# A change to a kernel

A Trainium2 kernel in raw Bass. Each change is traced through the code before it is run; then its result is given, and at the end why.

## The inputs

From the reference program:

~~~python
kernel_name = 'mk_flamingo_gated_d1_seqx_r8_9b323c'
~~~

The reference program's inputs, by name, type and shape:

~~~text
x: float32 [32, 64, 128]
ctx_1024: float32 [32, 64, 128]
mask_BxS2_bk0: bool [32, 64]
g_xattn: float32 [1]
g_ffn: float32 [1]
L0_xattn_g1: float32 [128]
L0_xattn_b1: float32 [128]
L0_xattn_g2: float32 [128]
L0_xattn_b2: float32 [128]
L0_xattn_Wq: float32 [128, 1024]
L0_xattn_Wkv: float32 [128, 2048]
L0_xattn_Wout: float32 [1024, 128]
L0_ffn_gate_w: float32 [8, 128]
L0_ffn_wi_gate: float32 [8, 512, 128]
L0_ffn_wi_up: float32 [8, 512, 128]
L0_ffn_wo: float32 [8, 128, 512]
~~~

## The kernel

This version passes the check below. Parts that the changes do not touch are left out, as marked.

~~~python
from contextlib import ExitStack
import concourse.bass as bass
from concourse import mybir
F32 = mybir.dt.float32
F32R = mybir.dt.float32r
BF16 = mybir.dt.bfloat16
U32 = mybir.dt.uint32
I32 = mybir.dt.int32
U8 = mybir.dt.uint8
ALU = mybir.AluOpType
ACT = mybir.ActivationFunctionType
AX_X = mybir.AxisListType.X
P = 128
B, S, D = 32, 64, 128
HEADS, DH = 16, 64
EPS = 1e-5
E, F = 8, 512
TOP_K = 2
N = B * S
CAP = max(int(N / E * 1.25), 1)
ROWS = TOP_K * CAP
# ... lines 22 to 24 left out
GB = 4
NG = B // GB
HALVES = 2 * GB
PAIRS = 4
GT = GB * S
TC = GT // P
ROW = D + 1
EMPTY = float(1 << 22)
FC = F // P
# ... lines 34 to 39 stand in the diff
    with ExitStack() as ctx:
        def sb(name, shape, dt=F32, scope=ctx):
            return scope.enter_context(nc.sbuf_tensor(name, shape, dt))
        def bank(name):
            return ctx.enter_context(nc.psum_tensor(name, [P, 512], F32))
        def sem(name):
            return ctx.enter_context(nc.semaphore(name))
        x_flat = x.rearrange("b s d -> (b s) d")
# ... lines 48 to 52 left out
        before = sb("before", [P, P], BF16)
# ... lines 54 to 60 left out
        minus_half = sb("minus_half", [P, GB])
# ... lines 62 to 68 left out
        A = sb("A", [P, 2, HEADS, D], F32R)
        Bw = sb("Bw", [P, 2, HEADS, D], F32R)
        tok = sb("tok", [P, 2, GB, D])
        X = sb("X", [P, 2, 2, GB, D], F32R)
        XT = sb("XT", [P, 2, 2, GB, P], F32R)
        stats = sb("stats", [P, GB, 6])
        moments = sb("moments", [P, GB, 2])
        var_adj = sb("var_adj", [P, GB])
        rstd = sb("rstd", [P, GB])
        mask_u8 = sb("mask_u8", [1, 2, GT], U8)
        mask_g = sb("mask_g", [1, 2, GB, S], BF16)
# ... lines 80 to 107 left out
        ratio1 = sb("ratio1", [P, TC])
        wts = sb("wts", [P, TC, TOP_K])
        wts_g = sb("wts_g", [P, TC, TOP_K])
# ... lines 111 to 116 stand in the diff
            gate_sb = sb("gate_sb", [E, D], F32, first)
            w_t = sb("w_t", [P, 3 * HEADS // 2, P], F32, first)
        with ExitStack() as second:
            px = sb("px", [P, 2, 2, GB, HEADS, S], F32R, second)
            q = sb("q", [P, 2, 2, GB, HEADS, S], F32R, second)
        with ExitStack() as third:
            hid = sb("hid", [P, TOP_K, 2, FC, CAP], F32R, third)
            hid_full = sb("hid_full", [P, 4, CAP], F32, third)
            yet = sb("yet", [P, ROWS], F32, third)
            ye = sb("ye", [P, 2, SC, D], F32, third)
            silu = sb("silu", [P, 2, CAP], F32, third)
            xe_t = sb("xe_t", [P, 2, 2, SC * P], F32R, third)
            xe = sb("xe", [P, 2, SC, ROW], F32, third)
            ewt = sb("ewt", [P, 2, 3, 2, FC, P], F32R, third)
            ew = sb("ew", [P, 2, 3, FC, P], F32, third)
            x1_all = sb("x1_all", [P, NT, D], F32, third)
        with ExitStack() as fourth:
            y_pick = sb("y_pick", [P, TOP_K, NT, D], F32, fourth)
            part = sb("part", [P, NT, D], F32, fourth)
# ... lines 136 to 138 left out
        tr_bank = bank("tr")
        px_bank = bank("pxb")
        q_bank = [bank("q0"), bank("q1")]
# ... lines 142 to 150 stand in the diff
        empty_ready, slots_empty = sem("empty_ready"), sem("slots_empty")
        const_step, consts = sem("const_step"), sem("consts")
        gate_copied, tanh_done = sem("gate_copied"), sem("tanh_done")
        wt_done, wt_copied = sem("wt_done"), sem("wt_copied")
        ab_done, ab_hi, ab_lo = sem("ab_done"), sem("ab_hi"), sem("ab_lo")
# ... lines 156 to 159 left out
        xt_done, xt_hi, xt_lo = sem("xt_done"), sem("xt_hi"), sem("xt_lo")
        q_done, q_hi, q_lo = sem("q_done"), sem("q_hi"), sem("q_lo")
# ... lines 162 to 165 left out
        px_done, px_hi, px_lo = sem("px_done"), sem("px_hi"), sem("px_lo")
# ... lines 167 to 172 left out
        slot_done = sem("slot_done")
# ... lines 174 to 177 left out
        turned, turned_hi, turned_lo, rows_done = sem("turned"), sem("turned_hi"), sem("turned_lo"), sem("rows_done")
# ... lines 179 to 203 left out
        TURN_AFTER = {0: 0, 1: 1, 2: 2, 5: 3, 6: 4}
        TURN_BANK = (tr_bank, r_bank, tr_bank, r_bank, tr_bank)
# ... lines 206 to 211 stand in the diff
        def turned_into(part, p, j):
            if j < 3:
                return flat(ewt[:, p, j, part])
            return xe_t[:, p, part, 0:512] if j == 3 else xe_t[:, p, part, 512:ROWS]
        def turn_bank(e, j):
            if isinstance(e, int) and e == 0:
                return (sc_bank[0], sc_bank[1], q_bank[0], r_bank, tr_bank)[j]
            return TURN_BANK[j]
        LAST = NG * HALVES
        block = ctx.enter_context(nc.Block())
        @block.sync
        def _(sp):
            def load_tok(n, p):
                sp.dma_start(tok[0:S, p], ctx_in[n * GB:(n + 1) * GB].rearrange("b s d -> s b d")).then_inc(in_tok[p], 16)
                sp.dma_start(tok[S:P, p], x[n * GB:(n + 1) * GB].rearrange("b s d -> s b d")).then_inc(in_tok[p], 16)
                sp.dma_start(mask_u8[:, p], mask[n * GB:(n + 1) * GB].rearrange("b s -> (b s)").unsqueeze(0)
                             ).then_inc(in_tok[p], 16)
            def load_resid(n, p):
                sp.dma_start(x1[:, p], x_flat[n * GT:(n + 1) * GT, :].rearrange("(c p) d -> p c d", p=P)
# ... lines 231 to 233 left out
            sp.dma_start(wkv_sb[:, 0:HEADS * DH], Wkv[:, 0:HEADS * DH]).then_inc(in_k, 16)
            for j, g in enumerate((g1, b1)):
                sp.dma_start(affine[0:S, j], g.partition_broadcast(S)).then_inc(in_affine, 16)
            for j, g in enumerate((g2, b2)):
                sp.dma_start(affine[S:P, j], g.partition_broadcast(S)).then_inc(in_affine, 16)
            sp.dma_start(wkv_sb[:, HEADS * DH:], Wkv[:, HEADS * DH:]).then_inc(in_v, 16)
# ... lines 240 to 253 left out
            def store_x1(n, p):
                sp.wait_ge(x1_done, n + 1)
                sp.dma_start(x1_tokens[n * GT:(n + 1) * GT, :].rearrange("(c p) d -> p c d", p=P), x1[:, p]
# ... lines 257 to 276 left out
            def load_inputs(e, p):
                sp.dma_start(xe[:, p], x_slots[bass.ds(e * ROWS, ROWS), :].rearrange("(c p) d -> p c d", p=P)
                             ).then_inc(in_xe[p], 16)
            sp.wait_ge(s_done, LAST)
# ... lines 281 to 311 left out
        def _(pool):
# ... lines 313 to 329 left out
            const(pool.memset(var_scale[S:P], 1.0 + EPS))
            const(pool.memset(var_eps[S:P], EPS * EPS))
# ... lines 332 to 350 left out
            def ln_rstd(n):
                pool.wait_ge(stats_step, n * 2 * GB + 2 * GB)
# ... lines 353 to 357 left out
            def ln_gain(n, p):
                pool.wait_ge(normed_done, n + 1)
                pool.tensor_tensor(tok[:, p], tok[:, p], affine[:, 0:1, :].broadcast_to((P, GB, D)),
                                   ALU.mult).then_inc(scaled_done, 1)
            def ln_shift(n, p):
                pool.wait_ge(scaled_done, n + 1)
                pool.tensor_tensor(tok[:, p], tok[:, p], affine[:, 1:2, :].broadcast_to((P, GB, D)),
# ... lines 365 to 381 left out
            def token_rstd(n):
                pool.wait_ge(t_stats_step, n * 2 * TC + 2 * TC)
                apart(pool)
                pool.tensor_scalar(t_var[:], t_moments[:, :, 1], EPS, None, ALU.add).then_inc(t_rstd_step, 1)
                pool.wait_ge(t_rstd_step, n * 2 + 1)
                pool.tensor_tensor(t_rstd[:], t_var[:], minus_half[:, 0:TC], ALU.pow).then_inc(t_rstd_step, 1)
            def number_tokens(n, p):
                pool.wait_ge(xn_free, n + 1)
                apart(pool)
                pool.tensor_copy(xn[:, p, :, D], token_f[:, bass.ds(n * TC, TC)]).then_inc(xn_done, 1)
            def count_tokens(n):
                pool.wait_ge(pos_done, n + 1)
                for c in range(TC):
                    pool.tensor_tensor(counts[:], counts[:], onehot[:, TOP_K * c:TOP_K * (c + 1), :].rearrange(
                        "p k e -> p (k e)"), ALU.add).then_inc(counts_step, 1)
                    pool.wait_ge(counts_step, n * TC + c + 2)
                pool.wait_ge(wts_done, n + 1)
                apart(pool)
                pool.tensor_copy(wts_all[:, bass.ds(n * TC, TC), :], wts_g[:]).then_inc(wts_kept, 1)
            def scatter(n, p, k):
                if k == 0:
                    pool.wait_ge(slot_done, n + 1)
                    apart(pool)
                for c in range(TC):
                    i = TOP_K * c + k
                    pool.indirect_dma_start(x_slots, bass.IndirectOffsetOnAxis(slot[:, p, i:i + 1], 0),
                                            xn[:, p, c], None, bounds_check=SLOTS - 1, oob_is_err=False
                                            ).then_inc(scattered[p], 16)
            def group(g, p, y, tail, ln, more):
                for i in range(HALVES):
                    normalise(g * HALVES + i, i)
                    if tail and i == 0:
                        token_rstd(g - 2)
                        number_tokens(g - 2, p)
                    if ln and i == 1:
                        ln_rstd(g + 2)
                    if more and i == 2:
# ... lines 419 to 422 left out
                        ln_shift(g + 2, p)
                    if tail and i == 5:
# ... lines 425 to 441 stand in the diff
                                   ALU.subtract).then_inc(hid_lo[0], 1)
            def send_rows(e, p, c):
                pool.indirect_dma_start(y_tokens, bass.IndirectOffsetOnAxis(row_i[:, p, c:c + 1], 0),
                                        ye[:, p, c], None, bounds_check=TOP_K * N - 1, oob_is_err=False
# ... lines 446 to 450 left out
            def expert(e, p, number):
                first = isinstance(e, int) and e == 0
                if not first:
                    if not (isinstance(e, int) and e == 1):
# ... lines 455 to 458 left out
                if not first:
# ... lines 460 to 474 left out
        def _(act):
            def copy_wt(k):
                act.wait_ge(wt_done, k + 1)
                act.copy(flat(w_t[:, 4 * k:4 * k + 4]), setup_banks[k][:]).then_inc(wt_copied, 1)
# ... lines 479 to 481 left out
            def X_round(n, p):
                if not (isinstance(n, int) and n < 2):
                    act.wait_ge(px_done, (n - 1) * HALVES)
                act.wait_ge(tok_done, n + 1)
                act.copy(X[:, p, 0], tok[:, p]).then_inc(X_hi, 1)
            def ab_round(k):
# ... lines 488 to 499 stand in the diff
            act.dma_start(gains[:, 0:1], g_xattn.partition_broadcast(P)).then_inc(in_small, 16)
            act.dma_start(gains[:, 1:2], g_ffn.partition_broadcast(P)).then_inc(in_small, 16)
            for k in range(4):
                ab_round(k)
            copy_wt(4)
# ... lines 505 to 515 stand in the diff
            def softmax(u, i, early):
                r = i % 2
                act.wait_ge(max_done, u + 1)
                if not early:
# ... lines 520 to 524 left out
            def probs_round(v, i, early):
                act.wait_ge(tr_done, v + 1)
                if not early:
                    act.wait_ge(px_done, v - 1)
                act.copy(probs_t[:, i % 2, 0], tr_bank[:]).then_inc(tr_hi, 1)
            def px_round(v, p, i):
                b, hf = divmod(i, 2)
                act.wait_ge(px_done, v + 1)
                act.copy(flat(px[:, p, 0, b, 8 * hf:8 * hf + 8]), px_bank[:]).then_inc(px_hi, 1)
            def copy_y(n):
                act.wait_ge(y_done, n + 1)
                act.copy(flat(yt[:]), y_bank[:, 0:GT]).then_inc(y_copied, 1)
            def copy_xnt(n):
                act.wait_ge(xnt_done, n + 1)
                act.copy(flat(xn_t[:]), r_bank[:, 0:GT]).then_inc(xnt_copied, 1)
# ... lines 540 to 542 left out
            def group(g, p, y, tail, ln, more):
                start = isinstance(g, int) and g == 0
                for i in range(HALVES):
                    u = g * HALVES + i
                    softmax(u, i, start and i < 2)
                    if ln and i == 7:
# ... lines 549 to 554 stand in the diff
                        px_round(u - 2, p if i >= 2 else 1 - p, (i - 2) % HALVES)
                    if not (start and i < 1):
                        probs_round(u - 1, (i - 1) % 2, start and i < 3)
                    if tail and i == 2:
# ... lines 559 to 579 stand in the diff
            turn_round(0, 0, 4)
            def hid_round(e, u):
                k, f = divmod(u, FC)
                act.wait_ge(hid_done, e * UNITS + u + 1)
                act.copy(hid[:, k, 0, f], hid_full[:, u % 4]).then_inc(hid_hi, 1)
            def copy_yet(e, k):
                act.wait_ge(yet_done, e * TOP_K + k + 1)
                act.copy(yet[:, k * CAP:(k + 1) * CAP], Y_BANK[k][:, 0:CAP]).then_inc(yet_copied, 1)
            def expert(e, p, number):
                first = isinstance(e, int) and e == 0
                for u in range(UNITS):
                    act.wait_ge(gu_done, e * UNITS + u + 1)
                    act.activation(silu[:, u % 2], sc_bank[u % 2][:, 0:CAP], ACT.Silu).then_inc(silu_done, 1)
                    if not (first and u == 0):
# ... lines 594 to 597 left out
                    if u == 2 and not first:
# ... lines 599 to 601 left out
                    if number is not None and u in TURN_AFTER:
                        turn_round(e + 1, 1 - p, TURN_AFTER[u])
# ... lines 604 to 607 left out
            for r in range(4):
                act.wait_ge(picked[r], 16 * TOP_K)
                for c in range(4 * r, 4 * r + 4):
                    act.activation(scaled[:, c], y_pick[:, 1, c], ACT.Copy, scale=wts_all[:, c, 1:2]
                                   ).then_inc(scaled2_done, 1)
        @block.tensor
        def _(pe):
            def product(o, w, v, n, start=True, stop=True, **kw):
                for t, (a, b) in enumerate(((0, 0), (0, 1), (1, 0))):
                    mm = pe.matmul(o, w(a), v(b), start=start and t == 0, stop=stop and t == 2, **kw)
                return mm
            def transpose_w(k):
                for j in range(4):
                    c = 4 * k + j
                    src = wq_sb[:, c * P:(c + 1) * P] if c < 8 else wkv_sb[:, (c - 8) * P:(c - 7) * P]
                    mm = pe.transpose(setup_banks[k][:, j * P:(j + 1) * P], src, ident[:])
                mm.then_inc(wt_done, 1)
            def transpose_tok(n, p, dst):
                pe.wait_ge(tok_done, n + 1)
                for b in range(GB):
                    mm = pe.transpose(dst[:, b * P:(b + 1) * P], tok[:, p, b], ident[:])
                mm.then_inc(xt_done, 1)
            def combine_weights(k):
                for j in range(4):
                    h = 8 * (k % 4 // 2) + 2 * j + k % 2
                    rows = slice(DH * (h % 2), DH * (h % 2) + DH)
                    if k < 4:
# ... lines 635 to 647 stand in the diff
            pe.wait_ge(in_q, 16)
            transpose_w(0)
            transpose_w(1)
# ... lines 651 to 654 left out
            for k in range(4):
                combine_weights(k)
# ... lines 657 to 660 left out
            pe.transpose(y_bank[:, 0:E], gate_sb[:], ident[0:E, 0:E]).then_inc(gate_done, 1)
            transpose_tok(0, 0, r_bank)
            pe.wait_ge(in_wout, 16)
# ... lines 664 to 679 stand in the diff
                    pe.wait_ge(mask_ready, g + 1)
                if i < 2:
                    pe.wait_ge(q_lo, g * 8 + 4 * i + 4)
                if not early:
                    pe.wait_ge(exp_done, (u - 1) * PAIRS)
                s = sc_bank[i % 2][:].rearrange("p (j k) -> p j k", j=PAIRS)
                pe.matmul(s[:, :, 0:S], ones[0:1, :], mask_g[:, p, b:b + 1].broadcast_to((1, PAIRS, S)),
                          start=True, stop=False, skip_group_check=True)
                for j in range(PAIRS):
                    h = 2 * (PAIRS * hf + j)
                    mm = product(s[:, j], lambda a: flat(q[:, p, a, b, h:h + 2]), lambda c: XT[:, p, c, b], P,
                                 start=False, stop=j == PAIRS - 1, skip_group_check=True)
                mm.then_inc(s_done, 1)
            def transpose_probs(v, i, early):
                pe.wait_ge(norm_done, v + 1)
                if not early:
                    pe.wait_ge(tr_lo, v)
                for j in range(PAIRS):
                    mm = pe.transpose(tr_bank[:, j * P:(j + 1) * P], probs[:, i % 2, j], ident[:])
                mm.then_inc(tr_done, 1)
            def mix(v, p, i, early):
                pe.wait_ge(tr_lo, v + 1)
                if i == 0:
                    pe.wait_ge(X_lo, 1 if early else mix_group[0] + 1)
                if not early:
                    pe.wait_ge(px_lo, v)
                product(px_bank[:], lambda a: X[:, p, a, i // 2], lambda b: probs_t[:, i % 2, b], 512
# ... lines 707 to 714 stand in the diff
                                 start=h == 0, stop=h == HEADS - 1)
                if h1 == HEADS:
                    mm.then_inc(y_done, 1)
            def transpose_y(n):
                pe.wait_ge(y_copied, n + 2)
                for c in range(TC):
                    mm = pe.transpose(r_bank[:, c * P:(c + 1) * P], yt[:, c], ident[:])
                mm.then_inc(yt_done, 1)
            def transpose_xn(n, p):
                pe.wait_ge(xn_done, n * (TC + 1) + TC + 1)
                for c in range(TC):
                    mm = pe.transpose(r_bank[:, c * P:(c + 1) * P], xn[:, p, c, 0:D], ident[:])
                mm.then_inc(xnt_done, 1)
            def route_logits(n):
                pe.wait_ge(xnt_copied, n + 1)
                for c in range(TC):
                    mm = pe.matmul(r_bank[:, c * E:(c + 1) * E], xn_t[:, c], gate_t[:], start=True, stop=True)
                mm.then_inc(logits_done, 1)
            def positions(n):
                pe.wait_ge(onehot_done, n + 1)
                pe.wait_ge(counts_step, n * TC + 1)
                for c in range(TC):
                    o = r_bank[:, 64 + c * TOP_K * E:64 + (c + 1) * TOP_K * E]
                    hot = [flat(onehot[:, TOP_K * a:TOP_K * (a + 1)]) for a in range(c + 1)]
                    pe.matmul(o, before[:], hot[c], start=True, stop=False)
                    for a in range(c):
                        pe.matmul(o, ones[:], hot[a], start=False, stop=False)
                    mm = pe.matmul(o, ones[:], counts[:], start=False, stop=True)
                mm.then_inc(pos_done, 1)
            def group(g, p, y, tail, ln, more):
                start = isinstance(g, int) and g == 0
                for i in range(HALVES):
                    u = g * HALVES + i
                    mix_group[0] = g
                    scores(g, p, u, i, start and i < 2)
                    if ln and i == 7:
                        if tail:
                            pe.wait_ge(slot_done, g - 1)
                        transpose_tok(g + 2, p, r_bank)
                    if more:
# ... lines 755 to 760 stand in the diff
                        transpose_y(g - 2)
                    if tail and i == 2:
                        transpose_xn(g - 2, p)
                    if tail and i == 3:
# ... lines 765 to 785 stand in the diff
                        pe.wait_ge(turned_lo, e * TURNS + max(j - 1, 0))
                    elif not (isinstance(e, int) and e == 1):
                        pe.wait_ge(ye_copied, (e - 2) * 2 + j - 2)
                    else:
                        pe.wait_ge(turned_lo, e * TURNS + j - 1)
                if j == 0:
                    pe.wait_ge(in_ew[p], number * 48)
                if j == 3:
                    pe.wait_ge(in_xe[p], number * 16)
                chunks = (ew[:, p, j, c] for c in range(FC)) if j < 3 else (
                    xe[:, p, c, 0:D] for c in range((j - 3) * 4, min(SC, (j - 2) * 4)))
# ... lines 797 to 808 stand in the diff
            turn(0, 0, 3, 1)
            turn(0, 0, 4, 1)
            def gate_up(e, p, u):
                k, f = divmod(u, FC)
                if not (isinstance(e, int) and e == 0 and u < 2):
                    pe.wait_ge(hid_done, e * UNITS + u - 1)
                for j, b in enumerate((sc_bank[u % 2], q_bank[u % 2])):
                    mm = product(b[:, 0:CAP], lambda a: ewt[:, p, j, a, f],
                                 lambda c: xe_t[:, p, c, k * CAP:(k + 1) * CAP], CAP)
                mm.then_inc(gu_done, 1)
            def down(e, p, k, f):
                pe.wait_ge(hid_lo[k], e * FC + f + 1)
                if f == 0 and not (isinstance(e, int) and e == 0):
                    pe.wait_ge(yet_copied, e * TOP_K + k - 1)
                mm = product(Y_BANK[k][:, 0:CAP], lambda a: ewt[:, p, 2, a, f], lambda b: hid[:, k, b, f], CAP,
                             start=f == 0, stop=f == FC - 1)
                if f == FC - 1:
                    mm.then_inc(yet_done, 1)
            def turn_back(e, piece, last=False):
# ... lines 828 to 831 left out
                for c in range(4 * piece, min(SC, 4 * piece + 4)):
                    mm = pe.transpose(BACK_BANK[piece][:, c % 4 * P:(c % 4 + 1) * P], yet[:, c * P:(c + 1) * P],
                                      ident[:])
                mm.then_inc(ye_done, 1)
            def expert(e, p, number):
                first = isinstance(e, int) and e == 0
                pe.wait_ge(turned_lo, e * TURNS + TURNS)
                for u in range(UNITS):
# ... lines 840 to 842 left out
                    elif not first:
                        down(e - 1, 1 - p, 1, FC - 2 + u)
                    if number is not None and u in TURN_AFTER:
                        turn(e + 1, 1 - p, TURN_AFTER[u], number)
                    if u in (3, 4) and not first:
# ... lines 848 to 854 left out
        def _(dve):
            def ln_stats(n, p, loads):
                dve.wait_ge(in_tok[p], loads * 48)
                for b in range(GB):
                    dve.bn_stats(stats[:, b], tok[:, p, b]).then_inc(stats_step, 1)
                dve.wait_ge(stats_step, n * 2 * GB + GB)
                if not isinstance(n, int):
                    apart(dve)
                for b in range(GB):
                    dve.bn_aggr(moments[:, b], stats[:, b]).then_inc(stats_step, 1)
            def ln_normalise(n, p):
                dve.wait_ge(rstd_step, n * 2 + 2)
                for b in range(GB):
# ... lines 868 to 870 left out
            def rest(out_lo, full, hi, wait_for, value, done, scale=None):
                dve.wait_ge(wait_for, value)
                if scale is None:
                    dve.tensor_tensor(out_lo, full, hi.bitcast(F32), ALU.subtract).then_inc(done, 1)
                else:
                    dve.scalar_tensor_tensor(out_lo, full, scale, hi.bitcast(F32), ALU.mult, ALU.subtract
                                             ).then_inc(done, 1)
            def xt_rest(n, p, src):
                rest(flat(XT[:, p, 1]), src[:], flat(XT[:, p, 0]), xt_hi, n + 1, xt_lo)
            def group_mask(n, p):
                dve.tensor_scalar(mask_g[:, p].rearrange("a b s -> a (b s)"), mask_u8[:, p], MASKED, MASKED,
                                  ALU.mult, ALU.subtract).then_inc(mask_ready, 1)
            def q_rest(n, p, k):
# ... lines 884 to 897 stand in the diff
            ln_normalise(0, 0)
            for k in range(4):
                ab_rest(k)
# ... lines 901 to 914 stand in the diff
                dve.wait_ge(s_done, u + 1)
                if not early:
# ... lines 917 to 922 left out
            def px_rest(v, p, i):
                b, hf = divmod(i, 2)
                rest(flat(px[:, p, 1, b, 8 * hf:8 * hf + 8]), px_bank[:], flat(px[:, p, 0, b, 8 * hf:8 * hf + 8]),
                     px_hi, v + 1, px_lo)
            def probs_rest(v, i):
                rest(probs_t[:, i % 2, 1], tr_bank[:], probs_t[:, i % 2, 0], tr_hi, v + 1, tr_lo)
            def residual(n, p, nh):
                dve.wait_ge(yt_done, n + 1)
                dve.wait_ge(in_resid[p], nh * 16 + 16)
                dve.scalar_tensor_tensor(flat(x1[:, p]), r_bank[:, 0:GT], tanhs[:, 0:1], flat(x1[:, p]),
                                         ALU.mult, ALU.add).then_inc(x1_done, 1)
                dve.wait_ge(x1_done, n + 1)
                for c in range(TC):
                    dve.bn_stats(t_stats[:, c], x1[:, p, c]).then_inc(t_stats_step, 1)
                dve.wait_ge(t_stats_step, n * 2 * TC + TC)
                apart(dve)
                for c in range(TC):
                    dve.bn_aggr(t_moments[:, c], t_stats[:, c]).then_inc(t_stats_step, 1)
            def token_norm(n, p):
                dve.wait_ge(t_rstd_step, n * 2 + 2)
                dve.wait_ge(xn_free, n + 1)
                for c in range(TC):
                    dve.tensor_scalar(xn[:, p, c, 0:D], x1[:, p, c], t_moments[:, c, 0:1], t_rstd[:, c:c + 1],
                                      ALU.subtract, ALU.mult).then_inc(xn_done, 1)
            ROUTE = 6
            def route(n):
                done = [0]
                def step(*several):
                    for ins in several:
                        ins.then_inc(route_step, 1)
                        done[0] += 1
                    dve.wait_ge(route_step, n * ROUTE + done[0])
                dve.wait_ge(logits_done, n + 1)
                step(dve.tensor_copy(flat(logits[:]), r_bank[:, 0:TC * E]))
                apart(dve)
                step(*(dve.max(top[:, c], logits[:, c]) for c in range(TC)))
                dve.tensor_tensor(gap[:], top[:, :, 1], top[:, :, 0], ALU.subtract).then_inc(gap_done, 1)
                step(*(dve.max_index(top_i[:, c], top[:, c], logits[:, c]) for c in range(TC)))
                step(dve.tensor_copy(choice[:].rearrange("p (c k) -> p c k", k=TOP_K), top_i[:, :, 0:TOP_K]))
                dve.wait_ge(counts_step, n * TC + 1)
                dve.tensor_tensor(onehot[:], iota_e[:].unsqueeze(1).broadcast_to((P, TC * TOP_K, E)),
                                  choice[:].unsqueeze(2).broadcast_to((P, TC * TOP_K, E)), ALU.is_equal
                                  ).then_inc(onehot_done, 1)
                assert done[0] == ROUTE
            PLACE = 9
            def place(n, p):
                done = [0]
                def step(*several):
                    for ins in several:
                        ins.then_inc(place_step, 1)
                        done[0] += 1
                    dve.wait_ge(place_step, n * PLACE + done[0])
                dve.wait_ge(ratio_done, n + 1)
                dve.wait_ge(pos_done, n + 1)
                step(dve.tensor_tensor(placed[:], r_bank[:, 64:64 + TC * TOP_K * E].rearrange(
                         "p (c e) -> p c e", e=E), onehot[:], ALU.mult),
                     dve.tensor_scalar(ratio1[:], ratio[:], 1.0, None, ALU.add),
                     dve.scalar_tensor_tensor(base[:], choice[:], float(ROWS), k_offset[:], ALU.mult, ALU.add))
                step(dve.tensor_reduce(pos[:], placed[:], AX_X, ALU.add),
                     dve.reciprocal(wts[:, :, 0], ratio1[:]))
                step(dve.tensor_tensor(base_k[:], base[:], pos[:], ALU.add),
                     dve.tensor_scalar(valid[:], pos[:], float(CAP), None, ALU.is_lt),
                     dve.tensor_tensor(wts[:, :, 1], ratio[:], wts[:, :, 0], ALU.mult))
                step(dve.scalar_tensor_tensor(moved[:], base_k[:], float(-SLOTS), valid[:], ALU.add, ALU.mult))
                dve.tensor_scalar(slot[:, p], moved[:], float(SLOTS), None, ALU.add).then_inc(slot_done, 1)
                dve.wait_ge(wts_kept, n + 1)
                dve.tensor_scalar(wts_g[:], wts[:], tanhs[:, 1:2], None, ALU.mult).then_inc(wts_done, 1)
                assert done[0] == PLACE
# ... lines 991 to 993 left out
            def group(g, p, y, tail, ln, more):
                start = isinstance(g, int) and g == 0
                gh = g // 2 if isinstance(g, int) else half[0]
                for i in range(HALVES):
                    u = g * HALVES + i
                    row_recip(u, i)
                    if ln and i == 7:
# ... lines 1001 to 1006 stand in the diff
                        row_max(u + 1, i + 1, start and i < 1)
                    if not (start and i < 1):
                        probs_rest(u - 1, i - 1)
                    if tail and i == 0:
# ... lines 1011 to 1016 stand in the diff
                        group_mask(g + 1, 1 - p)
                    if tail and i == 3:
                        route(g - 2)
                    if ln and i == 2:
                        ln_normalise(g + 2, p)
                    if tail and i == 5:
                        place(g - 2, p)
# ... lines 1024 to 1026 left out
            with dve.Fori(1, NG // 2 - 1) as it:
                half[0] = it
                group(it * 2, 0, True, True, True, True)
# ... lines 1030 to 1050 stand in the diff
            turn_rest(0, 0, 4)
            def hidden_rest(e, f):
                rest(hid[:, 1, 1, f], hid_full[:, f], hid[:, 1, 0, f], hid_hi, e * UNITS + FC + f + 1, hid_lo[1])
            def copy_rows(e, p, piece):
                dve.wait_ge(ye_done, e * 2 + piece + 1)
                dst = flat(ye[:, p, 4 * piece:min(SC, 4 * piece + 4)])
                dve.tensor_copy(dst, BACK_BANK[piece][:, 0:dst.shape[1]]).then_inc(ye_copied, 1)
            def expert(e, p, number):
                first = isinstance(e, int) and e == 0
                for u in range(UNITS):
# ... lines 1061 to 1063 left out
                    dve.tensor_tensor(hid_full[:, u % 4], silu[:, u % 2], q_bank[u % 2][:, 0:CAP], ALU.mult
                                      ).then_inc(hid_done, 1)
                    if u == 0 and not first:
# ... lines 1067 to 1069 left out
                    if u == 3 and not first and not (isinstance(e, int) and e == 1):
                        dve.wait_ge(ye_free, e - 1)
                    if u in (3, 4) and not first:
                        copy_rows(e - 1, 1 - p, u - 3)
                    if number is not None and u in TURN_AFTER:
                        turn_rest(e + 1, 1 - p, TURN_AFTER[u])
                if not first:
                    dve.wait_ge(ye_free, e)
                dve.tensor_tensor(row_i[:, p], xe[:, p, :, D], row_offset[:], ALU.add).then_inc(rows_done, 1)
# ... lines 1079 to 1094 left out
def kernel(**inputs):
    import numpy as _np
    import concourse.bacc as _bacc
    from concourse import mybir as _mybir
    from concourse.bass_utils import run_bass_kernel_spmd as _run
    nc = _bacc.Bacc("TRN2", target_bir_lowering=False, num_devices=1)
    arrays, args = {}, []
    for name in _INS:
        a = _np.ascontiguousarray(inputs[name])
        arrays[f"in_{name}_dram"] = a
        args.append(nc.dram_tensor(f"in_{name}_dram", a.shape, _mybir.dt.from_np(a.dtype), kind="ExternalInput").ap())
# ... lines 1106 to 1109 left out
~~~

## The check

Each version is built for the chip and then run in the instruction-level simulator with its race detector on. The run must end, and the outputs must be finite and agree with the reference within bounds. A version can fail by a data race, a semaphore race, a deadlock, NaN or inf, wrong values, a read of memory that it has not written, or a refusal by the build. The simulator fills memory that was never written with NaN and refuses most reads of bytes that still belong to an earlier tile.

## Change 1, to the kernel above

~~~diff
--- before.py
+++ after.py
@@ -34,6 +34,7 @@
 SC = ROWS // P
 NT = N // P
 HEADS_OF_SLOT = {2: (0, 3), 3: (3, 6), 4: (6, 9), 5: (9, 12), 6: (12, 14), 7: (14, 16)}
+HEADS_OF_SLOT_LAST = {2: (0, 4), 3: (4, 8), 4: (8, 12), 5: (12, 16)}
 assert ROWS % P == 0 and CAP <= 512 and NG % 2 == 0
 def flamingo_block(nc, x, ctx_in, mask, g_xattn, g_ffn, g1, b1, g2, b2, Wq, Wkv, Wout,
                    gate_w, wi_gate, wi_up, wo, out):
@@ -111,6 +112,7 @@
         wts_all = sb("wts_all", [P, NT, TOP_K])
         row_i = sb("row_i", [P, 2, SC], U32)
         with ExitStack() as first:
+            sb("px_of_parity_0", [P, 2, GB, HEADS, S], F32R, first)
             wq_sb = sb("wq_sb", [P, HEADS * DH], F32, first)
             wkv_sb = sb("wkv_sb", [P, 2 * HEADS * DH], F32, first)
             wout_sb = sb("wout_sb", [P, HEADS // 2, D], F32, first)
@@ -142,9 +144,6 @@
         y_bank = bank("yb")
         r_bank = bank("rb")
         setup_banks = [sc_bank[0], sc_bank[1], tr_bank, px_bank, q_bank[0], q_bank[1]]
-        SETUP_ORDER = (("queries", 0), ("queries", 1), ("output weights", 4), ("output weights", 5),
-                       ("queries", 2), ("queries", 3), ("output weights", 6), ("output weights", 7),
-                       ("queries", 4), ("queries", 5), ("queries", 6), ("queries", 7))
         in_q, in_k, in_v, in_wout, in_affine, in_small = sem("in_q"), sem("in_k"), sem("in_v"), sem("in_wout"), sem("in_affine"), sem("in_small")
         in_tok = [sem("in_tok0"), sem("in_tok1")]
         in_resid = [sem("in_resid0"), sem("in_resid1")]
@@ -206,6 +205,12 @@
         BACK_BANK = (r_bank, tr_bank)
         Y_BANK = (px_bank, y_bank)
         UNITS = TOP_K * FC
+        def query_bank(n, k):
+            if isinstance(n, int) and n == 0:
+                return (q_bank[0], q_bank[1], tr_bank, px_bank)[k % 4]
+            return q_bank[k % 2]
+        def weight_bank(k):
+            return setup_banks[k] if k < 4 else (y_bank, r_bank)[k % 2]
         def flat(ap):
             names = "abcdef"[:ap.ndim - 1]
             return ap.rearrange(f"p {' '.join(names)} -> p ({' '.join(names)})")
@@ -425,17 +430,22 @@
                         count_tokens(g - 2)
                     if tail and i == 6:
                         scatter(g - 2, p, 0)
+                    if not more and i == 6:
+                        token_rstd(g - 1)
+                        number_tokens(g - 1, 1 - p)
                     if tail and i == 7:
                         scatter(g - 2, p, 1)
                 if y and not tail:
                     pool.wait_ge(slots_empty, 32)
             schedule(pool, group)
-            for n in (NG - 2, NG - 1):
-                token_rstd(n)
-                number_tokens(n, n % 2)
-                count_tokens(n)
-                scatter(n, n % 2, 0)
-                scatter(n, n % 2, 1)
+            count_tokens(NG - 2)
+            scatter(NG - 2, 0, 0)
+            token_rstd(NG - 1)
+            number_tokens(NG - 1, 1)
+            scatter(NG - 2, 0, 1)
+            count_tokens(NG - 1)
+            scatter(NG - 1, 1, 0)
+            scatter(NG - 1, 1, 1)
             def hidden_rest(e, f):
                 pool.wait_ge(hid_hi, e * UNITS + f + 1)
                 pool.tensor_tensor(hid[:, 0, 1, f], hid_full[:, f], hid[:, 0, 0, f].bitcast(F32),
@@ -488,12 +498,12 @@
                 act.wait_ge(ab_done, k + 1)
                 h0 = 8 * (k % 4 // 2) + k % 2
                 dst = (A if k < 4 else Bw)[:, 0, h0:h0 + 7:2]
-                act.activation(dst, setup_banks[k % 4][:].rearrange("p (h d) -> p h d", h=4), ACT.Copy,
+                act.activation(dst, weight_bank(k)[:].rearrange("p (h d) -> p h d", h=4), ACT.Copy,
                                scale=SCALE if k < 4 else 1.0).then_inc(ab_hi, 1)
             def q_round(n, p, k):
                 act.wait_ge(q_done, n * 8 + k + 1)
                 act.copy(q[:, p, 0, :, 2 * k:2 * k + 2, :].rearrange("p b h s -> p h b s"),
-                         q_bank[k % 2][:].rearrange("p (h b s) -> p h b s", h=2, b=GB)).then_inc(q_hi, 1)
+                         query_bank(n, k)[:].rearrange("p (h b s) -> p h b s", h=2, b=GB)).then_inc(q_hi, 1)
             for k in range(4):
                 copy_wt(k)
             act.dma_start(gate_sb[:], gate_w).then_inc(in_small, 16)
@@ -505,11 +515,8 @@
             copy_wt(5)
             X_round(0, 0)
             xt_round(0, 0, r_bank)
-            for what, k in SETUP_ORDER:
-                if what == "queries":
-                    q_round(0, 0, k)
-                else:
-                    ab_round(k)
+            for k in range(8):
+                q_round(0, 0, k)
             xt_round(1, 1, y_bank)
             act.wait_ge(in_small, 48)
             act.activation(tanhs[:], gains[:], ACT.Tanh).then_inc(tanh_done, 1)
@@ -549,6 +556,8 @@
                         xt_round(g + 2, p, r_bank)
                     if more:
                         q_round(g + 1, 1 - p, i)
+                    if start and i < 4:
+                        ab_round(4 + i)
                     if more and i == 1:
                         X_round(g + 1, 1 - p)
                     if not (start and i < 2):
@@ -559,21 +568,22 @@
                         copy_xnt(g - 2)
                     if tail and i == 4:
                         gate_ratio(g - 2)
-                    if y and i == 7:
+                    if y and i == (7 if more else 5):
                         copy_y(g - 1)
             schedule(act, group)
-            px_round(LAST - 2, 1, HALVES - 2)
-            probs_round(LAST - 1, 1, False)
-            px_round(LAST - 1, 1, HALVES - 1)
             def turn_round(e, p, j):
                 act.wait_ge(turned, e * TURNS + j + 1)
                 dst = turned_into(0, p, j)
                 act.copy(dst, turn_bank(e, j)[:, 0:dst.shape[1]]).then_inc(turned_hi, 1)
+            px_round(LAST - 2, 1, HALVES - 2)
+            probs_round(LAST - 1, 1, False)
             copy_xnt(NG - 2)
+            px_round(LAST - 1, 1, HALVES - 1)
+            turn_round(0, 0, 0)
             gate_ratio(NG - 2)
+            turn_round(0, 0, 1)
             copy_y(NG - 1)
-            for j in range(3):
-                turn_round(0, 0, j)
+            turn_round(0, 0, 2)
             copy_xnt(NG - 1)
             gate_ratio(NG - 1)
             turn_round(0, 0, 3)
@@ -635,13 +645,15 @@
                         lhs, rhs = w_t[rows, h // 2], w_t[rows, 8 + h // 2]
                     else:
                         lhs, rhs = w_t[rows, 16 + h // 2], wout_sb[rows, h // 2]
-                    mm = pe.matmul(setup_banks[k % 4][:, j * P:(j + 1) * P], lhs, rhs, start=True, stop=True)
+                    mm = pe.matmul(weight_bank(k)[:, j * P:(j + 1) * P], lhs, rhs, start=True, stop=True)
                 mm.then_inc(ab_done, 1)
-            def project(n, p, k, fresh=False):
-                if not fresh:
+            def project(n, p, k):
+                if not (isinstance(n, int) and n == 0):
                     pe.wait_ge(q_lo, n * 8 + k - 1)
+                elif k >= 4:
+                    pe.wait_ge(q_lo, k - 3)
                 for h in (2 * k, 2 * k + 1):
-                    mm = product(q_bank[k % 2][:, (h % 2) * GT:(h % 2 + 1) * GT], lambda a: A[:, a, h],
+                    mm = product(query_bank(n, k)[:, (h % 2) * GT:(h % 2 + 1) * GT], lambda a: A[:, a, h],
                                  lambda b: XT[:, p, b, :, S:P], GT)
                 mm.then_inc(q_done, 1)
             pe.wait_ge(const_step, 4)
@@ -664,16 +676,11 @@
             pe.wait_ge(wt_copied, 6)
             pe.wait_ge(ab_lo, 4)
             pe.wait_ge(xt_lo, 1)
-            for what, k in SETUP_ORDER:
-                if what == "queries":
-                    project(0, 0, k, fresh=k < 2)
-                else:
-                    pe.wait_ge(ab_lo, k - 3)
-                    combine_weights(k)
+            for k in range(8):
+                project(0, 0, k)
             pe.wait_ge(gate_copied, 1)
             transpose_tok(1, 1, y_bank)
             pe.wait_ge(consts, 1)
-            pe.wait_ge(ab_lo, 8)
             def scores(g, p, u, i, early):
                 b, hf = divmod(i, 2)
                 if i == 0:
@@ -707,8 +714,10 @@
                         ).then_inc(px_done, 1)
             mix_group = [0]
             def out_heads(n, p, h0, h1):
+                early = isinstance(n, int) and n == NG - 1 and h1 <= HEADS // 2
+                if h0 == 0 or (h0 == HEADS // 2 and not early):
+                    pe.wait_ge(px_lo, n * HALVES + HALVES - early)
                 if h0 == 0:
-                    pe.wait_ge(px_lo, n * HALVES + HALVES)
                     pe.wait_ge(y_copied, n + 1)
                 for h in range(h0, h1):
                     mm = product(y_bank[:, 0:GT], lambda a: Bw[:, a, h], lambda b: px[:, p, b, :, h], GT,
@@ -755,6 +764,9 @@
                         if i == 0:
                             pe.wait_ge(xt_lo, g + 2)
                         project(g + 1, 1 - p, i)
+                    if start and i < 4:
+                        pe.wait_ge(xt_lo, 2) if i < 2 else pe.wait_ge(ab_lo, 3 + i)
+                        combine_weights(4 + i)
                     if tail and i == 0:
                         if isinstance(g, int) and g == NG - 1:
                             pass
@@ -765,21 +777,17 @@
                         route_logits(g - 2)
                     if tail and i == 5:
                         positions(g - 2)
-                    if y and i >= 2:
-                        out_heads(g - 1, 1 - p, *HEADS_OF_SLOT[i])
+                    heads = HEADS_OF_SLOT if more else HEADS_OF_SLOT_LAST
+                    if y and i in heads:
+                        out_heads(g - 1, 1 - p, *heads[i])
+                    if not more and i == 6:
+                        pe.wait_ge(slot_done, g - 1)
+                        transpose_y(g - 1)
                     if not (start and i < 2):
                         mix(u - 2, p if i >= 2 else 1 - p, (i - 2) % HALVES, start and i == 2)
                     if not (start and i < 1):
                         transpose_probs(u - 1, i - 1, start and i == 1)
             schedule(pe, group)
-            transpose_y(NG - 2)
-            mix(LAST - 2, 1, HALVES - 2, False)
-            transpose_probs(LAST - 1, 1, False)
-            transpose_xn(NG - 2, 0)
-            mix(LAST - 1, 1, HALVES - 1, False)
-            route_logits(NG - 2)
-            out_heads(NG - 1, 1, 0, HEADS)
-            positions(NG - 2)
             def turn(e, p, j, number):
                 if not (isinstance(e, int) and e == 0):
                     if j < 3:
@@ -797,12 +805,21 @@
                 for c, chunk in enumerate(chunks):
                     mm = pe.transpose(turn_bank(e, j)[:, c * P:(c + 1) * P], chunk, ident[:])
                 mm.then_inc(turned, 1)
+            mix(LAST - 2, 1, HALVES - 2, False)
+            transpose_probs(LAST - 1, 1, False)
+            transpose_xn(NG - 2, 0)
+            out_heads(NG - 1, 1, 0, HEADS // 2)
+            mix(LAST - 1, 1, HALVES - 1, False)
+            route_logits(NG - 2)
             turn(0, 0, 0, 1)
+            out_heads(NG - 1, 1, HEADS // 2, 3 * HEADS // 4)
+            positions(NG - 2)
+            turn(0, 0, 1, 1)
+            out_heads(NG - 1, 1, 3 * HEADS // 4, HEADS)
+            turn(0, 0, 2, 1)
             pe.wait_ge(slot_done, NG - 1)
             transpose_y(NG - 1)
-            turn(0, 0, 1, 1)
             transpose_xn(NG - 1, 1)
-            turn(0, 0, 2, 1)
             route_logits(NG - 1)
             positions(NG - 1)
             pe.wait_ge(slot_done, NG)
@@ -884,14 +901,14 @@
                 dve.wait_ge(q_hi, n * 8 + k + 1)
                 for h in (2 * k, 2 * k + 1):
                     ins = dve.tensor_tensor(q[:, p, 1, :, h, :],
-                                            q_bank[k % 2][:, (h % 2) * GT:(h % 2 + 1) * GT].rearrange(
+                                            query_bank(n, k)[:, (h % 2) * GT:(h % 2 + 1) * GT].rearrange(
                                                 "p (b s) -> p b s", b=GB),
                                             q[:, p, 0, :, h, :].bitcast(F32), ALU.subtract)
                 ins.then_inc(q_lo, 1)
             def ab_rest(k):
                 dst = A if k < 4 else Bw
                 h0 = 8 * (k % 4 // 2) + k % 2
-                rest(dst[:, 1, h0:h0 + 7:2], setup_banks[k % 4][:].rearrange("p (h d) -> p h d", h=4),
+                rest(dst[:, 1, h0:h0 + 7:2], weight_bank(k)[:].rearrange("p (h d) -> p h d", h=4),
                      dst[:, 0, h0:h0 + 7:2], ab_hi, k + 1, ab_lo, SCALE if k < 4 else None)
             ln_stats(0, 0, 1)
             group_mask(0, 0)
@@ -901,14 +918,11 @@
             dve.wait_ge(gate_done, 1)
             dve.tensor_copy(gate_t[:], y_bank[:, 0:E]).then_inc(gate_copied, 1)
             xt_rest(0, 0, r_bank)
-            for what, k in SETUP_ORDER:
-                if what == "queries":
-                    q_rest(0, 0, k)
-                else:
-                    ab_rest(k)
-                if (what, k) == ("queries", 1):
+            for k in range(8):
+                q_rest(0, 0, k)
+                if k == 1:
                     ln_stats(1, 1, 1)
-                if (what, k) == ("queries", 3):
+                if k == 3:
                     ln_normalise(1, 1)
             xt_rest(1, 1, y_bank)
             def row_max(u, i, early):
@@ -1001,6 +1015,8 @@
                         xt_rest(g + 2, p, r_bank)
                     if more:
                         q_rest(g + 1, 1 - p, i)
+                    if start and i < 4:
+                        ab_rest(4 + i)
                     if not (start and i < 2):
                         px_rest(u - 2, p if i >= 2 else 1 - p, (i - 2) % HALVES)
                     if not (not more and i == 7):
@@ -1011,6 +1027,10 @@
                         residual(g - 2, p, gh - 1)
                     if tail and i == 1:
                         token_norm(g - 2, p)
+                    if not more and i == 6:
+                        residual(g - 1, 1 - p, NG // 2 - 1)
+                    if not more and i == 7:
+                        token_norm(g - 1, 1 - p)
                     if ln and i == 1:
                         ln_stats(g + 2, p, gh + 2)
                     if more and i == 3:
@@ -1030,21 +1050,19 @@
                 group(it * 2 + 1, 1, True, True, True, True)
             group(NG - 2, 0, True, True, False, True)
             group(NG - 1, 1, True, True, False, False)
-            residual(NG - 2, 0, NG // 2 - 1)
-            px_rest(LAST - 2, 1, HALVES - 2)
-            probs_rest(LAST - 1, 1)
-            token_norm(NG - 2, 0)
-            px_rest(LAST - 1, 1, HALVES - 1)
-            route(NG - 2)
-            place(NG - 2, 0)
             def turn_rest(e, p, j):
                 dst, hi = turned_into(1, p, j), turned_into(0, p, j)
                 rest(dst, turn_bank(e, j)[:, 0:dst.shape[1]], hi, turned_hi, e * TURNS + j + 1, turned_lo)
+            px_rest(LAST - 2, 1, HALVES - 2)
+            probs_rest(LAST - 1, 1)
+            px_rest(LAST - 1, 1, HALVES - 1)
+            route(NG - 2)
             turn_rest(0, 0, 0)
+            place(NG - 2, 0)
+            turn_rest(0, 0, 1)
             residual(NG - 1, 1, NG // 2 - 1)
-            turn_rest(0, 0, 1)
+            turn_rest(0, 0, 2)
             token_norm(NG - 1, 1)
-            turn_rest(0, 0, 2)
             route(NG - 1)
             place(NG - 1, 1)
             turn_rest(0, 0, 3)
~~~

### Trace

1. Hunks in order.
   - `HEADS_OF_SLOT_LAST` gives four heads per slot in slots 2 to 5.
   - `px_of_parity_0` is a placeholder at the head of scope `first` (SBUF).
   - `SETUP_ORDER` goes; `query_bank` and `weight_bank` replace fixed bank choices.
   - Pool: the tail work of group NG-2 is partly moved into slot 6 of the last group.
   - ACT, PE, DVE: setup runs `project` 0 to 7 in sequence, and weights 4 to 7 move into slots 0 to 3 of group 0.
   - PE: `project` and `out_heads` get new waits (`q_lo`, `px_lo`).
   - Last group: `copy_y` at slot 5, `transpose_y`, `residual`, `token_rstd` at slot 6, `token_norm` at slot 7.
   - Epilogue: `turn(0, 0, 0..2)` is interleaved with pieces of `out_heads(NG - 1, ...)`; ACT and DVE are reordered to match.

2. Space in `first`: wq 4096 + wkv 8192 + wout 8·128·4 = 4096 + gate 512 + w_t 24·128·4 = 12288, total 29184 bytes. The placeholder is 2·4·16·64·4 = 32768, so the scope reaches 61952. Scope `second` holds px (65536) and q (65536), so the maximum does not grow. px[:, 0] covers 0 to 32768 and px[:, 1] covers 32768 to 65536, relative to the scope base. The weights now lie under px[:, 1] and clear of q, which starts at 65536.

3. Are `w_t` and `wout_sb` overwritten before `combine_weights(4..7)` in group 0? Group 0 writes px parity 0 only. Parity 1 is first written by `px_round` for v = 8, after `act.wait_ge(px_done, v + 1)`, that is 9. PE issues mix 8 long after combine 7, and the Trainium skill (TensorE page) states that matmuls complete in program order. That suspicion closes.

4. Query banks for n = 0: q0, q1, tr, px, then again. `elif k >= 4: pe.wait_ge(q_lo, k - 3)` needs q_lo 1, 2, 3, 4 for k = 4 to 7, which is the rest of query k-4 in the same bank. For k = 2 and 3, tr and px last held weights 2 and 3, covered by `pe.wait_ge(ab_lo, 4)`. Afterwards `transpose_probs(0)` writes tr with no wait of its own, but `scores` at i = 1 has waited q_lo ≥ 8 earlier on PE. `project(1, 1, 0)` waits q_lo ≥ 7 and needs only 5 for q0. The bank reuse holds.

5. Weight banks: k = 4 and 6 use y, k = 5 and 7 use r. Slots 0 and 1 wait `xt_lo` 2, so both token transposes have been read out. Slot 2 waits ab_lo 5 and slot 3 waits ab_lo 6. Is r_bank free when `transpose_tok(2, 0, r_bank)` writes it in slot 7, now that `pe.wait_ge(ab_lo, 8)` is gone? `project` in slot 6 waits q_lo ≥ 13, which comes from `q_rest` in DVE slot 4, behind `ab_rest(7)` in slot 3 on a queue the PSUM page calls strict FIFO; completing in that order is what the two-instruction `q_rest` with a single increment already needs. `ab_rest(7)` waits for ACT through `ab_hi`. The r_bank write is ordered. The reads of Bw in group 1 sit behind px_lo ≥ 8, also after `ab_rest(7)`.

6. Is there a cycle in group 0? Slot 2 on PE needs ab_lo 5 from DVE slot 0, which needs ab_hi 5 from ACT slot 0 and ab_done 5 from PE slot 0. Slot 3 needs the slot 1 equivalents. DVE's `row_max(u + 1)` comes after `ab_rest` and needs the next PE `scores`, which waits at most for exp_done of slot u-1. No cycle.

7. Last group (g = NG-1, p = 1): heads 0 to 16 are finished in slots 2 to 5, and ACT copies y at slot 5. PE slot 6 waits `slot_done` ≥ NG-2, supplied by `place(g - 2)` at DVE slot 5, fed by `positions` at PE slot 5. Then `transpose_y(NG - 2)` feeds `residual` at DVE slot 6, then Pool's `token_rstd`, then `token_norm` at slot 7. Each of these waits points to an earlier or equal slot. The source of `xn_free` is left out, so it gets no finding.

8. `out_heads(NG - 1, 1, 0, 8)` has `early` true and waits px_lo ≥ NG·8 - 1. Heads 0 to 7 come from hf = 0, whose last piece is i = 6, the seventh of the group, so that count fits. The call with h0 = 8 waits the full NG·8.

9. Epilogue aliasing: the `turn_round(0, 0, 0..2)` destinations are in `ewt[:, 0, j]` in scope `third`, laid over px and q. Offsets: hid 2·2·4·320·4 = 20480; hid_full 5120 gives 25600; yet 2560 gives 28160; ye 5120 gives 33280; silu 2560 gives 35840; xe_t 10240 gives 46080; xe 2·5·129·4 = 5160 gives 51240. So ewt starts at 51240 (a few bytes later with padding). `ewt[:, 0, 0, 0]` covers 51240 to 53288 and `ewt[:, 0, 0, 1]` covers 53288 to 55336.

10. px[:, 1, 1] (parity 1, low part) begins at 49152, with 4096 per b and 256 per head. Its b = 0, heads 8 to 15 cover 51200 to 53248. Those bytes are under `ewt[:, 0, 0, 0]`. Heads 8 of b = 1 start at 55296, also touched by `ewt[:, 0, 0, 1]`. Padding of tens of bytes leaves the overlap in place.

11. Who orders these? PE now issues `turn(0, 0, 0, 1)` and only then `out_heads(NG - 1, 1, HEADS // 2, 3 * HEADS // 4)`, which reads px[:, 1, 0..1, :, 8..11], and later heads 12 to 15. ACT runs `px_round(LAST - 1, ...)`, then `turn_round(0, 0, 0)` with only `act.wait_ge(turned, e * TURNS + j + 1)`, that is turned ≥ 1. That increment comes from the turn ahead of the remaining `out_heads`. ACT's `copy_y(NG - 1)`, which waits y_done, now stands after `turn_round(0, 0, 1)`. So nothing holds the ewt write behind PE's read of px heads 8 to 15.

12. Did the removed order hold it? Before the change, `out_heads(NG - 1, 1, 0, HEADS)` stood ahead of every `turn` on PE, so turned ≥ 1 implied all px reads were done. That cover is gone. `turn_round(0, 0, 1)`, at 55336 to 57384, likewise meets heads 12 to 15 of b = 1 (56320 to 57344), read after turn 1. DVE's `turn_rest` writes have the same gap, since they wait only on `turned_hi`.

13. Weighing: the setup rearrangement and the last-group moves close on counted waits. The epilogue leaves ACT writes to `ewt[:, 0, 0]` and PE reads of `px[:, 1, 1]` on the same bytes without an order. That is unordered on every schedule; wrong values would be only a possible consequence. The forecast is a report from the race detector on SBUF.

Verdict before the run: it fails with a data race (chance of passing: 7 in 100).

### Result

The version failed with a data race.

~~~text
RaceCondition: Single-core race (core 0)
READ(px) without proper synchronization with prior op WRITE(ewt) which is Activation instruction #503, but this READ is only synchronized with Activation instructions through #502.
Prior Instruction I-1759 : ACT TensorCopy wait:S[turned]>=1 out=[dt.float32r@ewt_set:[[6144, 128], [1, 512]]] in=[dt.float32@sc0_set:[[512, 128], [1, 512]]]  update:S[turned_hi]++1
Current Instruction I-4311 :  PE Matmult out=[dt.float32@yb_set:[[512, 128], [1, 256]]] in=[dt.float32r@px_set+12800:[[16384, 128], [1024, 4], [1, 64]], dt.float32r@Bw_set+1024:[[4096, 128], [1, 128]]] start_tensor_calc=False stop_tensor_calc=False tile_size=(128, 128) tile_position=(0, 0) 
~~~

## Trying a fix

Step 11 already found this fault. I-1759 is `turn_round(0, 0, 0)` writing `ewt`; I-4311 is the PE product for head 8, reading `px_set+12800` = 8192 + 4096 + 512. ACT needs all heads read first; waiting on `y_done` there also covers turns 1 and 2.

~~~diff
--- before.py
+++ after.py
@@ -580,4 +580,5 @@
             copy_xnt(NG - 2)
             px_round(LAST - 1, 1, HALVES - 1)
+            act.wait_ge(y_done, NG)
             turn_round(0, 0, 0)
             gate_ratio(NG - 2)
~~~

`y_done` reaches NG on the product of head 15, so all three `turn_round` writes, and the `turn_rest` writes behind `turned_hi`, follow every `px` read. PE reaches that product through `positions(NG - 2)`, whose `onehot_done` comes from DVE's `route`, ahead of `turn_rest`; neither needs ACT's later `gate_ratio`, so no cycle appears. The early `token_norm` and its left-out `xn_free` source remain the main risk of a second fault. Chance of passing: 87 in 100.

The patched version passed the check.

The run bears out the one added wait: no race and no cycle remain in the simulator, though the patched version was not run on a chip. The patch cures the fault. PE keeps its interleaving of `turn` with `out_heads`. ACT gives up the overlap of `turn_round(0, 0, 0)`, and of the `gate_ratio(NG - 2)` behind it, with the last `out_heads` products.

## Why change 1 failed

The deciding rule, from the message and the code: before one engine overwrites reused bytes, it needs an order that covers their last reader on another engine. Before change 1 the whole of `out_heads(NG - 1, 1, 0, HEADS)` preceded every `turn` on PE, so `turned` covered those reads, and ACT's `copy_y(NG - 1)` also came first.

A chip would be exposed too: the Trainium skill's architecture page calls unsynchronised concurrent access to the same memory a real hazard. Wrong values there are possible; this was not run.

The trace in hindsight. Steps 9 to 11 decided it.

Step 4's "with no wait of its own" is true only of `tr_lo`: `transpose_probs` still waits for `norm_done` ≥ 1. The bank reuse holds all the same.

Step 6 is false in "waits at most for exp_done of slot u-1": `scores` for slot 1 waits for `q_lo` ≥ 8, already supplied by the setup.

Step 12 overreaches in "DVE's `turn_rest` writes have the same gap". By the printed sizes, the j = 0 write reaches 40 bytes of head 8 of batch 1 (55296 to 55336), so the gap is real there. The j = 1 write, 57384 to 59432, touches no head still unread. The ACT overlap in that step stands by the arithmetic.

Step 7 left `xn_free` open on unprinted lines; the passing run shows no fault there. The padding in steps 9 and 10 is a guess.

To carry over. When work is reordered around buffers that share bytes through scopes, compute the byte ranges and check that the count waited for before each overwrite can be reached only after the last read and the last write that another engine makes of those bytes in the old buffer.
